# A change to a kernel

A Trainium2 kernel in raw Bass. Each change is traced through the code before it is run; then its result is given, and at the end why.

## The inputs

The reference program's inputs, by name, type and shape:

~~~text
L0_attn_x: float32 [2, 2048, 256]
L0_attn_query_proj: float32 [16, 16, 256]
L0_attn_key_proj: float32 [16, 16, 256]
L0_attn_value_proj: float32 [16, 64, 256]
L0_attn_output_proj: float32 [256, 16, 64]
L0_ffn_w_gate: float32 [704, 256]
L0_ffn_w_up: float32 [704, 256]
L0_ffn_w_down: float32 [256, 704]
L0_c: float32 [2, 256]
L0_wmod: float32 [256, 1536]
~~~

## The kernel

This version passes the check below. Parts that the changes do not touch are left out, as marked.

~~~python
import concourse.bass as bass
from concourse import mybir
from contextlib import ExitStack
F32 = mybir.dt.float32
F16 = mybir.dt.float16
BF16 = mybir.dt.bfloat16
I32 = mybir.dt.int32
F32R = mybir.dt.float32r
ALU = mybir.AluOpType
ACT = mybir.ActivationFunctionType
AX = mybir.AxisListType
B, N, D, H, VD, F = 2, 2048, 256, 16, 64, 704
HV = H * VD
P = 128
NT = N // P
EPS = 1e-5
BELOW_ONE = 1.0 - 2.0 ** -24
SNAP = 1.5 * 2.0 ** 22
EXPONENT = 0x7F800000
SQUARE = (2.0 ** 23 / 12.0) ** 0.5
FLOOR = 5461.0 * 1024.0
LEAST = 1e-30
GROUP = 4
NG = NT // GROUP
JT = H * NT
JG = JT // GROUP
UNITS = 2 * JT
LAG = 7
ERING = 8
EARLY = 9
FCH = 6
TILES = B * NT
QUADS = TILES // GROUP
V_AT, E_AT = 98272, 163808
WV_AT, WO_AT, OST_AT, VP_AT, WGU_AT, WQ_AT, WK_AT = 90080, 81888, 73696, 67552, 56288, 54240, 52192
HI_AT, ST_AT = 48096, 35808
class Tally:
    def __init__(self, sem, step=1):
        self.sem, self.step = sem, step
    def past(self, k):
        return self.sem, self.step * (k + 1)
class Own:
    def __init__(self, sem):
        self.sem, self.n = sem, 0
    def next(self):
        self.n += 1
        return self.sem, self.n
# ... lines 48 to 57 left out
        table, last = {}, [None] * 4
        for use, q in order:
# ... lines 60 to 64 left out
def adaln_block(nc, x, cT, wmod, wq, wk, wv, wo, wgu, wd, out):
    ctx = ExitStack()
    with ctx:
        def sb(name, shape, dt=F32):
            return ctx.enter_context(nc.sbuf_tensor(name, shape, dt))
        def place(name, shape, at, dt=F32):
            return nc.alloc_sbuf_tensor_at(name, shape, dt, offset=at)
        def tally(name, step=1):
            return Tally(ctx.enter_context(nc.semaphore(name)), step)
        def own(name):
            return Own(ctx.enter_context(nc.semaphore(name)))
        pe, act, dve, pool, sp = nc.tensor, nc.scalar, nc.vector, nc.gpsimd, nc.sync
        qk_d = nc.dram_tensor("qk_parts", [B, 2, 2, 256, N], F16).ap()
        o_d = nc.dram_tensor("o_heads", [B, 2, HV, N], F32).ap()
        rows_d = nc.dram_tensor("mod_rows", [4, B, D], F32).ap()
# ... lines 80 to 101 left out
        ost = place("ost", [P, 1024], OST_AT)
        ost_hi = place("ost_hi", [P, 1024], OST_AT + 4096, F32R)
        vp = place("vp", [P, 3, GROUP, 2, VD], VP_AT)
        nm = sb("nm", [P, 4, GROUP, 2])
        ssum = sb("ssum", [P, 4, GROUP, 2])
        dlt = sb("dlt", [P, 4, GROUP, 2])
        cor = sb("cor", [P, 4, GROUP, 2])
# ... lines 109 to 126 left out
        slot = [ctx.enter_context(nc.psum_tensor(f"slot{i}", [P, 1024], F32)) for i in range(3)]
        acc = ctx.enter_context(nc.psum_tensor("acc", [P, 1024], F32))
        quarter = [slot[2][:, 0:512], slot[2][:, 512:1024], acc[:, 0:512], acc[:, 512:1024]]
        def region(tensor, at, *shape):
            size = 1
            for s in shape:
                size *= s
            v = tensor[:, at:at + size]
            if len(shape) == 2:
                return v.rearrange("p (a b) -> p a b", b=shape[1])
            if len(shape) == 3:
                return v.rearrange("p (a b c) -> p a b c", b=shape[1], c=shape[2])
            return v
        def blocks(ap):
            return ap.rearrange("p (a b) -> p a b", b=16)
        def wide(ap, nb):
            return ap.unsqueeze(2).to_broadcast([P, nb, 16])
# ... lines 144 to 160 left out
        xn_r = region(e_sb, 0, NG, GROUP, D)
        part_r = [e_sb[:, at:at + 2048].bitcast(F16).rearrange("p (r a n) -> p r a n", r=4, a=2) for at in (8192, 10240)]
        wsq = [region(e_sb, 12288, 2, 256), region(e_sb, 12800, 2, 256)]
        x_t = x.rearrange("(b t p) d -> b p t d", p=P, t=NT)
        out_t = out.rearrange("(t p) d -> t p d", p=P)
        wm_d = wmod.rearrange("(k p) n -> p k n", p=P)
        v_v = v_sb[:, :].rearrange("p (t n) -> p t n", n=HV)
        e_v = e_sb[:, :].rearrange("p (r n) -> p r n", n=N)
        o_r = place("o_r", [P, 2, 2, 8, 256], V_AT, F32R)
        upper = place("upper", [P, 8, HV], V_AT + 8192 * 4, F32R)
# ... lines 171 to 192 left out
        tp = slot[2]
        proj = [slot[i][:, 0:D] for i in range(3)] + [acc[:, 0:D]] * (TILES - 3)
        def down_at(i):
            return acc[:, 512:512 + D] if i + 1 < TILES else acc[:, 0:D]
        def mix_range(i):
            return 0 if 0 <= i - 3 < TILES else F, F + D if 0 <= i - 1 < TILES else F
        got_c, got_mod, got_mod2 = tally("got_c", 16), tally("got_mod", 16), tally("got_mod2", 16)
        got_qkw, got_wv, got_wo = tally("got_qkw", 32), tally("got_wv", 16), tally("got_wo", 16)
# ... lines 201 to 203 left out
        stack_in = [tally(f"stack_in{s}", 128) for s in range(2)]
        o_out = tally("o_out", 64)
        o_in = [tally(f"o_in{s}", 32) for s in range(2)]
        x_in = [tally(f"x_in{s}", 16) for s in range(2)]
        out_out = [tally(f"out_out{s}", 16) for s in range(3)]
        made_ident, made_half, rstd_made, wv_low = tally("made_ident"), tally("made_half"), tally("rstd_made"), tally("wv_low")
        diff_made, vp_made = tally("diff_made"), tally("vp_made")
        wsq_made, root_made = tally("wsq_made"), tally("root_made")
        wo_split, wd_folded, spread = tally("wo_split"), tally("wd_folded"), tally("spread")
        head_split = tally("head_split")
        input_made, in_scaled, hid_scaled = tally("input_made"), tally("in_scaled"), tally("hid_scaled")
        pool_own = own("pool_own")
        c_exp, wqk_high, wv_high, tok_out = tally("c_exp"), tally("wqk_high"), tally("wv_high"), tally("tok_out")
        part_high, v_act, gu_turned = tally("part_high"), tally("v_act"), tally("gu_turned")
        dn_turned, exped, cor_made, took_high = tally("dn_turned"), tally("exped"), tally("cor_made"), tally("took_high")
        wgu_high, wdb_high, xq_high, hq_high = tally("wgu_high"), tally("wdb_high"), tally("xq_high"), tally("hq_high")
        silu_made, mix_squared, zx_made = tally("silu_made"), tally("mix_squared"), tally("zx_made")
        c_silu, mod_cols, xn_made, var_made = tally("c_silu"), tally("mod_cols"), tally("xn_made"), tally("var_made")
        part_low, wqk_low, tok_low, v_dve = tally("part_low"), tally("wqk_low"), tally("tok_low"), tally("v_dve")
        most_made, ratio_made, even_made = tally("most_made"), tally("ratio_made"), tally("even_made")
        lines_made = tally("lines_made")
        rows_read, rows_made, gu_quant, dn_quant = tally("rows_read"), tally("rows_made"), tally("gu_quant"), tally("dn_quant")
        maxed, took_low = tally("maxed"), tally("took_low")
        wgu_low, wdb_low, x2_made, moments = tally("wgu_low"), tally("wdb_low"), tally("x2_made"), tally("moments")
        var2_made, hid_mul, out_made = tally("var2_made"), tally("hid_mul"), tally("out_made")
        mix_normal, mix_added, mix_snapped = tally("mix_normal"), tally("mix_added"), tally("mix_snapped")
        xq_low, hq_low = tally("xq_low"), tally("hq_low")
        dve_own = own("dve_own")
        mod_mm, rows_mm, tok_turned, qk_mm = tally("mod_mm"), tally("rows_mm"), tally("tok_turned"), tally("qk_mm")
        v_mm, gu_turn, dn_turn, scored = tally("v_mm"), tally("gu_turn"), tally("dn_turn"), tally("scored")
        half_attended = tally("half_attended")
        attended, bound_mm, proj_mm, x_turned = tally("attended"), tally("bound_mm"), tally("proj_mm"), tally("x_turned")
        gate_mm, up_mm, h_turned, down_mm = tally("gate_mm"), tally("up_mm"), tally("h_turned"), tally("down_mm")
        rstd2_made = tally("rstd2_made")
        uses, last_uses = bank_uses()
        def values_copied(b, i, c):
            if i < EARLY:
                return v_act.past(b * (NT + EARLY) + 2 * i + c)
            return v_dve.past(b * (NT - EARLY) + i - EARLY) if c else v_act.past(b * (NT + EARLY) + EARLY + i)
        def quarter_read(use):
            kind, n = use
            if kind == "qk":
                return part_low.past(n)
            if kind == "v":
                tile, c = divmod(n, 2)
                return values_copied(*divmod(tile, NT), c)
            if kind == "rows":
                return rows_read.past(n)
            if kind == "gu":
                return gu_turned.past(n)
            return dn_turned.past((0, 2, 3, 5)[n])
        def quarter_of(b, kind, n):
            return quarter[uses[b][kind, n][0]]
        def normalised(b, g):
            return xn_made.past(b * NG + g)
        def load_x(b, g):
            sp.dma_start(x_v[:, g * GROUP:(g + 1) * GROUP, :],
                         x_t[b][:, g * GROUP:(g + 1) * GROUP, :]).then_inc(got_x[g].sem, 16)
        def load_qk_weights():
            sp.dma_start(wq_s[:, :, :], wq.rearrange("(k p) n -> p k n", p=P)).then_inc(got_qkw.sem, 16)
            sp.dma_start(wk_s[:, :, :], wk.rearrange("(k p) n -> p k n", p=P)).then_inc(got_qkw.sem, 16)
        def load_stack(b, h):
            s = h % 2
            if h >= 2:
                sp.wait_ge(*scored.past(b * UNITS + 2 * ((h - 2) * NT + NT - 1) + 1))
            rows = slice(h * 16, h * 16 + 16)
            q, k = qk_d[b, 0, :, rows, :], qk_d[b, 1, :, rows, :]
            odd = q.rearrange("a r (f c n) -> c a r f n", c=2, n=512)
            for c in range(2):
                for t in range(2):
                    at = c * 64 + t * 32
                    sp.dma_start(stq[at:at + 32, s, :].rearrange("p (f n) -> p f n", n=512),
                                 odd[c]).then_inc(stack_in[s].sem, 16)
                    sp.dma_start(stk[at:at + 32, s, :], k[t:t + 1].to_broadcast([2, 16, N])).then_inc(stack_in[s].sem, 16)
        def store_head(b, h):
            sp.wait_ge(*head_split.past(4 * (b * H + h) + 3))
            for part, src in enumerate((ost_hi[:, :].bitcast(F32), ost[:, :])):
                for half in range(2):
                    sp.dma_start(o_d[b, part, h * VD:(h + 1) * VD, half * 1024:(half + 1) * 1024],
                                 src[half * VD:(half + 1) * VD, :]).then_inc(o_out.sem, 16)
        def load_heads(u):
            b, r = divmod(u, NT // 2)
            if u >= 2:
                sp.wait_ge(*proj_mm.past(2 * u - 3))
            sp.wait_ge(*o_out.past(b * H + H - 1))
            for part in range(2):
                sp.dma_start(o_r[:, u % 2, part].bitcast(F32),
                             o_d[b, part, :, r * 256:(r + 1) * 256].rearrange("(c p) n -> p c n", p=P)).then_inc(o_in[u % 2].sem, 16)
        def load_tokens(q):
            b, r = divmod(q, NG)
            if q >= 2:
                sp.wait_ge(*x2_made.past(GROUP * q - GROUP - 1))
            sp.dma_start(xi_r[q % 2], x_t[b][:, r * GROUP:(r + 1) * GROUP, :]).then_inc(x_in[q % 2].sem, 16)
        def sync_program():
# ... lines 298 to 305 left out
            for b in range(B):
                if b:
                    sp.wait_ge(*attended.past(b * JT - 1))
                    for i in range(2):
                        sp.dma_start(wd_r[i], wd[i * P:(i + 1) * P, :]).then_inc(got_wd.sem, 16)
# ... lines 311 to 325 left out
                if b == 0:
                    sp.wait_ge(*rows_made.past(0))
                    for t, v in enumerate(row_order):
                        sp.dma_start(rows_d[v], mrow[32 * t:32 * t + B, :]).then_inc(rows_out.sem, 16)
                for j in range(JT + LAG):
                    if j == NT and b == 0:
                        sp.wait_ge(*rows_out.past(0))
                        for v, t in enumerate((ga, sbr, cb1, gb)):
                            sp.dma_start(t[:, :, :], rows_d[v:v + 1].to_broadcast([P, B, D])).then_inc(got_rows.sem, 16)
                    if j == ERING and b == B - 1:
                        sp.wait_ge(*v_mm.past(2 * B * NT - 1))
                        sp.dma_start(wo_s[:, :, :], wo.rearrange("(k p) n -> p k n", p=P)).then_inc(got_wo.sem, 16)
                    if j == JT - 8 and b + 1 < B:
                        sp.wait_ge(*vp_made.past(b * JG + JG - 4))
                        for g in range(NG):
                            load_x(b + 1, g)
                    if j in (JT - 8, JT - 4) and b == B - 1:
                        q = (j - JT + 8) // 4
                        sp.wait_ge(*vp_made.past(b * JG + JG - 4 + q))
                        load_heads(q)
                    if j == JT and b == B - 1:
                        sp.wait_ge(*vp_made.past(b * JG + JG - 2))
                        for q in range(2):
                            load_tokens(q)
# ... lines 350 to 366 left out
        def products(o, pairs):
            for n, (xl, xh, wl, wh) in enumerate(pairs):
                for m, (a, w) in enumerate(((xh, wh), (xh, wl), (xl, wh))):
                    mm = pe.matmul(o, a, w, start=(n == 0 and m == 0), stop=(n == len(pairs) - 1 and m == 2))
            return mm
        def idle_turns(o, n):
            for _ in range(n):
                pe.transpose(o[:, 0:P], ident[:, :], ident[:, :])
        def turn_tokens(b, g):
            z = slot[g % 2]
            pe.wait_ge(*normalised(b, g))
            if g >= 2:
                pe.wait_ge(*tok_out.past(b * NG + g - 2))
            elif b:
                pe.wait_ge(*exped.past(b * UNITS - 1))
            elif g == 1:
                pe.wait_ge(*ratio_made.past(0))
            if b == 0 and g == 0:
                pe.wait_ge(*made_ident.past(1))
            for k in range(2):
                for i in range(GROUP):
                    mm = pe.transpose(z[:, k * 512 + i * P:k * 512 + (i + 1) * P],
                                      xn_r[:, g, i, k * P:(k + 1) * P], ident[:, :])
            mm.then_inc(tok_turned.sem)
        def take_quarter(b, kind, n):
            q, before = uses[b][kind, n]
            if before:
                pe.wait_ge(*quarter_read(before))
            elif b == 0 and q < 2:
                pe.wait_ge(*mod_cols.past(0))
            elif b and q < 2:
                pe.wait_ge(*exped.past(b * UNITS - 1))
            elif b:
                pe.wait_ge(*(took_low if q == 2 else took_high).past(b * H - 1))
            return quarter[q]
        def bounds():
            pe.wait_ge(*wsq_made.past(0))
            pe.wait_ge(*most_made.past(0))
            for o in range(2):
                for r in range(2):
                    at = 4 * o + 2 * r
                    for k in range(2):
                        mm = pe.matmul(slot[1][:, at:at + 2], wsq[o][:, k, r * P:(r + 1) * P], most[:, 0, k, :],
                                       start=(k == 0), stop=(k == 1))
            mm.then_inc(bound_mm.sem)
        def queries_keys(b, g, r):
            w_lo, w_hi = (wq_lo, wq_hi) if r < 2 else (wk_lo, wk_hi)
            rows = r % 2
            o = take_quarter(b, "qk", (b * NG + g) * 4 + r)
            products(o, [(w_lo[:, k, rows * P:(rows + 1) * P], w_hi[:, k, rows * P:(rows + 1) * P],
                          hT_lo[g][:, k, :], hT_hi[g][:, k, :]) for k in range(2)]).then_inc(qk_mm.sem)
        def values(b, i, c):
            g, m = divmod(i, GROUP)
            o = take_quarter(b, "v", 2 * (b * NT + i) + c)
            products(o, [(hT_lo[g][:, k, m * P:(m + 1) * P], hT_hi[g][:, k, m * P:(m + 1) * P],
                          wv_lo[:, k, c * 512:(c + 1) * 512], wv_hi[:, k, c * 512:(c + 1) * 512])
                         for k in range(2)]).then_inc(v_mm.sem)
        def mod_rows_pe():
            pe.wait_ge(*got_mod2.past(0))
            pe.wait_ge(*lines_made.past(0))
            o = take_quarter(0, "rows", 0)
            for k in range(2):
                for t, v in enumerate(row_order):
                    mm = pe.matmul(o[32 * t:32 * t + 32, 0:D], lines[:, k].rearrange("p a b -> p (a b)"),
                                   wm[:, k, 512 + v * D:512 + (v + 1) * D], start=(k == 0), stop=(k == 1))
            mm.then_inc(rows_mm.sem)
        def turn_gate_up():
            pe.wait_ge(*gu_quant.past(1))
            for n in range(6):
                k, lo = n // 3, n % 3 * 4
                o = take_quarter(0, "gu", n)
                for j in range(min(4, 11 - lo)):
                    mm = pe.transpose(o[:, j * P:(j + 1) * P], wgu_r[:, lo + j, k * P:(k + 1) * P], ident[:, :])
                mm.then_inc(gu_turn.sem)
        def turn_down():
            pe.wait_ge(*dn_quant.past(1))
            for n in range(4):
                dt, lo, m = n // 2, (0, 4)[n % 2], (4, 2)[n % 2]
                o = take_quarter(1, "dn", n)
                for j in range(m):
                    w = min(P, F - (lo + j) * P)
                    mm = pe.transpose(o[0:w, j * P:(j + 1) * P],
                                      wd_r[dt][:, (lo + j) * P:(lo + j) * P + w], ident[:, :])
                mm.then_inc(dn_turn.sem)
        def prepare_pe(b):
            if b == 0:
                turn_tokens(0, 0)
                bounds()
                idle_turns(acc, 14)
            for g in range(NG):
                pe.wait_ge(*tok_low.past(b * NG + g))
# ... lines 458 to 472 left out
            if b:
                turn_down()
            else:
                turn_gate_up()
        def scores(b, j, half):
            h, i = divmod(j, NT)
            u = 2 * j + half
            s = u % 3
            if half == 0 and i == 0:
                pe.wait_ge(*stack_in[h % 2].past(b * (H // 2) + h // 2))
            if u >= 3:
                pe.wait_ge(*exped.past(b * UNITS + u - 3))
            elif s < 2:
                pe.wait_ge(*tok_out.past(b * NG + 2 + s))
            else:
                for q in range(2):
                    pe.wait_ge(*quarter_read(last_uses[b][q]))
            for c in range(2):
                for side in range(2):
                    mm = pe.matmul(slot[s][side * VD:(side + 1) * VD, c * 512:(c + 1) * 512],
                                   stk[c * 64:c * 64 + 64, h % 2, i * P + side * VD:i * P + (side + 1) * VD],
                                   stq[c * 64:c * 64 + 64, h % 2, half * 512:half * 512 + 512], start=True, stop=True)
            mm.then_inc(scored.sem)
        def attend(b, n):
            pair, step = divmod(n, 4)
            j = 2 * pair + step % 2
            last = step >= 2
            h, i = divmod(j, NT)
            g, gi = divmod(j, GROUP)
            if step == 0 and gi == 0:
                pe.wait_ge(*vp_made.past(b * JG + g))
            if step == 0 and i == 0 and h:
                pe.wait_ge(*took_low.past(b * H + h - 1))
                pe.wait_ge(*took_high.past(b * H + h - 1))
            elif step == 0 and i == 0:
                for q in range(2, 4):
                    pe.wait_ge(*quarter_read(last_uses[b][q]))
            if step == 2:
                pe.wait_ge(*half_attended.past(b * JT // 2 + pair))
            for side in range(2):
                c = (pair + last + side) % 2
                rows = slice(side * 64, side * 64 + 64)
                for half in range(2):
                    n0 = half * 1024 + c * 512
                    mm = pe.matmul(acc[half * VD:(half + 1) * VD, c * 512:(c + 1) * 512], vp[rows, g % 3, gi, half, :],
                                   e_v[rows, j % ERING, n0:n0 + 512], start=(i == 0 and not last),
                                   stop=(i == NT - 1 and last))
            if step == 1:
                mm.then_inc(half_attended.sem)
            if last:
                mm.then_inc(attended.sem)
        def project(i):
            u, r = divmod(i, 2)
            b = i // NT
            if r == 0:
                pe.wait_ge(*o_in[u % 2].past(u // 2))
            if i % NT == 0:
                pe.wait_ge(*wo_split.past(8 * b + 7))
            if i < 3:
                pe.wait_ge(*exped.past(B * UNITS - 1))
            elif i == 3:
                pe.wait_ge(*took_low.past(B * H - 1))
            else:
                pe.wait_ge(*x2_made.past(i - 1))
            products(proj[i], [(o_r[:, u % 2, 1, c, r * P:(r + 1) * P], o_r[:, u % 2, 0, c, r * P:(r + 1) * P],
                                wo_lo[b][:, c, :], wo_hi[b][:, c, :]) for c in range(8)]).then_inc(proj_mm.sem)
        def turn_x(i):
            pe.wait_ge(*in_scaled.past(i))
            if i:
                pe.wait_ge(*xq_low.past(i - 1))
            else:
                pe.wait_ge(*took_high.past(B * H - 1))
            for k in range(2):
                mm = pe.transpose(acc[:, 768 + k * P:768 + (k + 1) * P],
                                  mix_q[:, (i + 1) % 2, F + k * P:F + (k + 1) * P], ident[:, :])
            mm.then_inc(x_turned.sem)
        def down(i):
            b = i // NT
            pe.wait_ge(*hq_low.past(i))
            if i % NT == 0:
                pe.wait_ge(*wdb_low.past(b))
            if i == TILES - 1:
                pe.wait_ge(*x2_made.past(TILES - 1))
            elif i:
                pe.wait_ge(*out_made.past(i - 1))
            products(down_at(i), [(hqT_lo[:, i % 2, c, :], hqT_hi[i % 2][:, c // 2, c % 2 * P:(c % 2 + 1) * P], wdb_lo[b][:, c, :],
                                            wdb_hi[b][:, c, :]) for c in range(FCH)]).then_inc(down_mm.sem)
        def turn_h(i):
            pe.wait_ge(*hid_scaled.past(i))
            if i:
                pe.wait_ge(*hq_low.past(i - 1))
            else:
                pe.wait_ge(*x2_made.past(2))
            for c in range(FCH):
                mm = pe.transpose(tp[:, c * P:(c + 1) * P], mix_q[:, (i + 3) % 2, c * P:(c + 1) * P], ident[:, :])
            mm.then_inc(h_turned.sem)
        def gate_up(i):
            pe.wait_ge(*xq_low.past(i))
            if i:
                pe.wait_ge(*hid_mul.past(i - 1))
                pe.wait_ge(*silu_made.past(i - 1))
            else:
                pe.wait_ge(*wgu_low.past(1))
                pe.wait_ge(*x2_made.past(1))
            for w in range(2):
                for c in range(2):
                    n0 = w * F + c * 352
                    mm = products(gu[w][:, c * 512:c * 512 + 352],
                                  [(xqT_lo[:, i % 2, k, :], xqT_hi[:, i % 2, k, :], wgu_lo[:, k, n0:n0 + 352],
                                    wgu_hi[k][:, n0:n0 + 352]) for k in range(2)])
                mm.then_inc((up_mm if w else gate_mm).sem)
        def tensor_program():
            pe.wait_ge(*made_ident.past(1))
            idle_turns(acc, 26)
            pe.wait_ge(*got_mod.past(0))
            pe.wait_ge(*c_silu.past(0))
            for j in range(4):
                for k in range(2):
                    mm = pe.matmul(slot[2][:, 2 * j:2 * j + 2], wm[:, k, j * P:(j + 1) * P], sc4[:, 1, k, :],
                                   start=(k == 0), stop=(k == 1))
            mm.then_inc(mod_mm.sem)
            idle_turns(acc, 6)
            for b in range(B):
                prepare_pe(b)
                for j in range(JT + LAG):
                    if j == JT + 3 and b == B - 1:
                        project(0)
                        project(1)
                    jv = j - LAG
                    begins = jv > 0 and jv % NT == 0
                    for half in range(2):
                        if j < JT:
                            scores(b, j, half)
                        if jv >= 0 and not begins:
                            attend(b, 2 * jv + half)
                    if begins:
                        attend(b, 2 * jv)
                        attend(b, 2 * jv + 1)
                    if j < NT - EARLY:
                        for c in range(2):
                            values(b, EARLY + j, c)
                    if b + 1 < B and j in (JT + 3, JT + 5):
                        turn_tokens(b + 1, (j - JT) // 2 - 1)
            project(2)
            for i in range(2, TILES + 4):
                if i <= TILES + 1:
                    turn_x(i - 2)
                if 4 <= i <= TILES + 2:
                    turn_h(i - 4)
                if i == TILES + 2:
                    pe.wait_ge(*hid_mul.past(TILES - 1))
                    idle_turns(slot[0], 30)
                    turn_h(TILES - 1)
                if i + 1 < TILES:
                    project(i + 1)
                if i <= TILES + 1:
                    gate_up(i - 2)
                if i >= 4:
                    down(i - 4)
        def high(dst, src):
            return act.copy(dst, src)
        def take_tokens(b, g):
            z = slot[g % 2]
            act.wait_ge(*tok_turned.past(b * NG + g))
            if b == 0 and g == 0:
                act.wait_ge(*mod_cols.past(0))
            if b and g < 2:
                act.wait_ge(*attended.past(b * JT - 6 + g))
            for dst in (hT[g], hT_hi[g]):
                for k in range(2):
                    ins = act.activation(dst[:, k, :], z[:, k * 512:(k + 1) * 512], ACT.Identity,
                                         bias=sa[:, k, b:b + 1], scale=a1[:, k, b:b + 1])
            ins.then_inc(tok_out.sem)
        def part_act(b, g, r):
            n = (b * NG + g) * 4 + r
            act.wait_ge(*qk_mm.past(n))
            if g >= 2 or b:
                act.wait_ge(*part_out[g % 2][r].past((b * NG + g) // 2 - 1))
            if n == 0:
                act.wait_ge(*even_made.past(0))
            act.activation(part_r[g % 2][:, r, 0, :], quarter_of(b, "qk", n), ACT.Copy,
                           scale=even[:, r // 2, r % 2, b:b + 1]).then_inc(part_high.sem)
        def take_values_act(b, i):
            if i == 0:
                act.wait_ge(*normalised(b, NG - 1))
            if b == 0 and i == 4:
                act.wait_ge(*rows_mm.past(0))
            if b == 0 and i == 10:
                act.wait_ge(*rows_made.past(0))
            if b == 0 and i == 12:
                act.wait_ge(*rows_out.past(0))
            for c in range(2 if i < EARLY else 1):
                n = 2 * (b * NT + i) + c
                act.wait_ge(*v_mm.past(n))
                act.copy(v_sb[:, i * HV + c * 512:i * HV + (c + 1) * 512], quarter_of(b, "v", n)).then_inc(v_act.sem)
        def prepare_act(b):
            if b == 0:
# ... lines 670 to 674 left out
                take_tokens(0, 0)
            else:
                act.wait_ge(*attended.past(b * JT - 1))
            for g in range(NG):
                for r in range(4):
# ... lines 680 to 689 left out
            if b == 0:
                for n in range(6):
                    k, lo = n // 3, n % 3 * 4
                    m = min(4, 11 - lo)
                    act.wait_ge(*gu_turn.past(n))
                    act.copy(wguT[:, k, lo * P:(lo + m) * P], quarter_of(b, "gu", n)[:, 0:m * P]).then_inc(gu_turned.sem)
            else:
                for n in range(4):
                    dt, lo = n // 2, (0, 4)[n % 2]
                    o = quarter_of(b, "dn", n)
                    act.wait_ge(*dn_turn.past(n))
                    for j, r, c in ((0, P, 4),) if lo == 0 else ((0, P, 1), (1, VD, 1)):
                        act.copy(wdT[0:r, lo + j:lo + j + c, dt * P:(dt + 1) * P],
                                 o[0:r, j * P:(j + c) * P].rearrange("p (a b) -> p a b", b=P)).then_inc(dn_turned.sem)
        def exponent(b, j, half):
            g, i = divmod(j, GROUP)
            u = 2 * j + half
            act.wait_ge(*maxed.past(b * UNITS + u))
            if half == 0 and j >= ERING:
                act.wait_ge(*attended.past(b * JT + j - ERING))
            act.activation(e_v[:, j % ERING, half * 1024:(half + 1) * 1024], slot[u % 3][:, :], ACT.Exp,
                           bias=nm[:, g % 4, i, half:half + 1], accum_out=ssum[:, g % 4, i, half:half + 1]).then_inc(exped.sem)
        def attend_act(b):
            act.wait_ge(*v_mm.past(2 * (b * NT + EARLY) - 1))
            for p in range(2):
                for r in range(4):
                    act.wait_ge(*part_out[p][r].past(b * NG // 2 + 1))
            for j in range(JT + LAG):
                jv = j - LAG
                if j == ERING - 2:
                    act.wait_ge(*v_mm.past(2 * (b * NT + 3 * GROUP) - 1))
                if j == ERING - 1:
                    act.wait_ge(*v_mm.past(2 * (b * NT + NT) - 1))
                if b + 1 < B and j in (JT + 4, JT + 6):
                    take_tokens(b + 1, (j - JT) // 2 - 2)
                for half in range(2):
                    if half == 1 and jv >= 0 and jv % NT == NT - 1:
                        h = jv // NT
                        act.wait_ge(*attended.past(b * JT + jv))
                        if b * H + h >= 1:
                            act.wait_ge(*o_out.past(b * H + h - 1))
                        act.copy(ost[:, 512:1024], acc[:, 512:1024]).then_inc(took_high.sem)
                    if j < JT:
                        exponent(b, j, half)
                    if half == 0 and j < NT - EARLY:
                        take_values_act(b, EARLY + j)
                    if half == 0 and j % GROUP == 0 and GROUP <= j <= JT:
                        g = j // GROUP - 1
                        act.wait_ge(*diff_made.past(b * JG + g))
                        act.activation(cor[:, g % 4], dlt[:, g % 4], ACT.Exp).then_inc(cor_made.sem)
                if j == JT + 2 and b == B - 1:
                    act.wait_ge(*vp_made.past(B * JG - 1))
                    for k in range(2):
                        high(wgu_hi[k][:, :], wguT[:, k, :]).then_inc(wgu_high.sem)
                    stretch(0)
                    square(1)
                    stretch(1)
        def split_down_act(b):
            act.wait_ge(*wd_folded.past(b * FCH + FCH - 1))
            high(wdb_hi[b][:, :, :], wdb[b][:, :, :]).then_inc(wdb_high.sem)
        def square(i):
            lo, hi = mix_range(i)
            act.wait_ge(*mix_normal.past(i - 1))
            act.activation(mix_sq[:, lo:hi], mix_n[:, lo:hi], ACT.Square, scale=SQUARE).then_inc(mix_squared.sem)
        def stretch(i):
            act.wait_ge(*rstd2_made.past(i))
            if i:
                act.wait_ge(*input_made.past(i - 1))
            act.activation(zx, x2_r[:, i % 7, :], ACT.Identity, bias=shift[:, i % 2:i % 2 + 1],
                           scale=rstd[:, i % 2, 0:1]).then_inc(zx_made.sem)
        def take_x(i):
            act.wait_ge(*x_turned.past(i))
            if i >= 2:
                act.wait_ge(*up_mm.past(i - 2))
            high(xqT_hi[:, i % 2].rearrange("p a b -> p (a b)"), acc[:, 768:1024]).then_inc(xq_high.sem)
        def take_h(i):
            act.wait_ge(*h_turned.past(i))
            if i >= 2:
                act.wait_ge(*down_mm.past(i - 2))
            high(hqT_hi[i % 2], tp[:, 0:768].rearrange("p (a b) -> p a b", b=D)).then_inc(hq_high.sem)
        def silu(i):
            act.wait_ge(*gate_mm.past(i))
            if i >= 2:
                act.wait_ge(*hid_mul.past(i - 2))
            act.activation(sg[:, i % 2, :].rearrange("p (a b) -> p a b", b=352),
                           gu[0][:, :].rearrange("p (a b) -> p a b", b=512)[:, :, 0:352], ACT.Silu).then_inc(silu_made.sem)
        def scalar_program():
            act.dma_start(sc4[:, 0], cT).then_inc(got_c.sem, 16)
            act.dma_start(wm[:, :, 0:512], wm_d[:, :, 0:512]).then_inc(got_mod.sem, 16)
            act.wait_ge(*got_c.past(0))
            act.activation(sc4[:, 1], sc4[:, 0], ACT.Exp, scale=-1.0).then_inc(c_exp.sem)
            for b in range(B):
                prepare_act(b)
                attend_act(b)
            act.wait_ge(*attended.past(B * JT - 1))
            for i in range(2, TILES + 4):
                if i <= TILES + 1:
# ... lines 787 to 799 left out
        def low(eng, dst, full, hi):
            return eng.tensor_tensor(dst, full, hi.bitcast(F32), ALU.subtract)
        def settle(ins):
            sem, n = dve_own.next()
            ins.then_inc(sem)
            dve.wait_ge(sem, n)
        def stats(b, g):
            dve.wait_ge(*got_x[g].past(b))
            for i in range(GROUP):
                ins = dve.bn_stats(st6[:, g, i, :], x_v[:, g * GROUP + i, :])
            settle(ins)
            for i in range(GROUP):
                ins = dve.bn_aggr(mv[:, g, i, :], st6[:, g, i, :])
            settle(ins)
            dve.tensor_scalar(ve[:, g, :], mv[:, g, :, 1], EPS, None, ALU.add).then_inc(var_made.sem)
        def normalise(b, g):
            dve.wait_ge(*rstd_made.past(b * NG + g))
            if b:
                dve.wait_ge(*attended.past(b * JT - 8 + g // 2))
            for i in range(GROUP):
                ins = dve.tensor_scalar(xn_r[:, g, i, :], x_v[:, g * GROUP + i, :], mv[:, g, i, 0:1],
                                        rstd[:, g, i:i + 1], ALU.subtract, ALU.mult)
            ins.then_inc(xn_made.sem)
        def low_tokens(b, g):
            dve.wait_ge(*tok_out.past(b * NG + g))
            low(dve, hT_lo[g][:, :, :], hT[g], hT_hi[g][:, :, :]).then_inc(tok_low.sem)
        def weight_step(b, n):
# ... lines 827 to 833 left out
            if n == 0 and b == 1:
                dve.wait_ge(*got_wd.past(0))
                dve.wait_ge(*o_out.past(H - 1))
            if s == 0:
                ins = dve.tensor_reduce(amax, blocks(src), AX.X, ALU.max, apply_absolute_value=True)
# ... lines 839 to 852 left out
            else:
                dve.tensor_tensor(blocks(src), blocks(xn), wide(scale, nb), ALU.mult).then_inc((dn_quant if b else gu_quant).sem)
                return
            settle(ins)
        def mod_rows_dve():
            o = quarter_of(0, "rows", 0)
            dve.wait_ge(*rows_mm.past(0))
            dve.tensor_copy(mrow[64:96, :], o[64:96, 0:D])
            dve.tensor_scalar(mrow[96:128, :], o[96:128, 0:D], 1.0, None, ALU.add)
            sign, size, gate, src = tmp[0:64, 0, :], tmp[0:64, 1, :], mrow[0:64, :], o[0:64, 0:D]
            settle(dve.tensor_scalar(sign, src, 0.0, 2.0, ALU.is_ge, ALU.mult))
            dve.scalar_tensor_tensor(size, sign, -1.0, src, ALU.add, ALU.mult).then_inc(rows_read.sem)
            dve.wait_ge(*rows_read.past(0))
            settle(dve.tensor_scalar(size, size, 0.25, None, ALU.max))
            dve.scalar_tensor_tensor(gate, sign, -1.0, size, ALU.add, ALU.mult).then_inc(rows_made.sem)
        def level():
            dve.wait_ge(*bound_mm.past(0))
            settle(dve.tensor_scalar(bound[:, :, :, :], slot[1][:, 0:8].rearrange("p (o r b) -> p o r b", r=2, b=B),
                                     LEAST, None, ALU.max))
            settle(dve.reciprocal(even[:, 1], bound[:, 1]))
            dve.tensor_tensor(bound[:, 0], bound[:, 0], even[:, 1], ALU.mult).then_inc(ratio_made.sem)
            dve.wait_ge(*root_made.past(0))
            settle(dve.tensor_scalar(bound[:, 0].bitcast(I32), bound[:, 1].bitcast(I32), EXPONENT, None, ALU.bitwise_and))
            dve.reciprocal(even[:, 1], bound[:, 0])
            dve.tensor_scalar(even[:, 0], bound[:, 0], 0.25, None, ALU.mult).then_inc(even_made.sem)
            dve.wait_ge(*even_made.past(0))
        def part_dve(b, g, r):
            n = (b * NG + g) * 4 + r
            dve.wait_ge(*part_high.past(n))
            dve.scalar_tensor_tensor(part_r[g % 2][:, r, 1, :], quarter_of(b, "qk", n), even[:, r // 2, r % 2, b:b + 1],
                                     part_r[g % 2][:, r, 0, :], ALU.mult, ALU.subtract).then_inc(part_low.sem)
        def take_values_dve(b, i):
            tile = b * NT + i
            dve.wait_ge(*v_mm.past(2 * tile + 1))
            if b == 0 and i == 12:
                dve.wait_ge(*rows_out.past(0))
            if b == 0 and i == 13:
                dve.wait_ge(*gu_turn.past(5))
            if b and i == 10:
                dve.wait_ge(*dn_turn.past(3))
            dve.tensor_copy(v_sb[:, i * HV + 512:(i + 1) * HV], quarter_of(b, "v", 2 * tile + 1)).then_inc(v_dve.sem)
        def prepare_dve(b):
            if b == 0:
# ... lines 896 to 903 left out
                stats(0, 2)
            step = 0
            for g in range(NG):
                for r in range(4):
# ... lines 908 to 910 left out
                        low_tokens(0, 1)
                        stats(0, 3)
                    if b == 0 and g == 0 and r == 3:
                        normalise(0, 3)
                    if b == 0 and g == NG - 1:
                        weight_step(b, step)
                        step += 1
                if g + 2 < NG:
                    low_tokens(b, g + 2)
            for s in range(step, 18):
                if b == 0 and s == 13:
                    mod_rows_dve()
                weight_step(b, s)
        def maximum(b, j, half):
            g, i = divmod(j, GROUP)
            u = 2 * j + half
            dve.wait_ge(*scored.past(b * UNITS + u))
            dve.tensor_reduce(nm[:, g % 4, i, half:half + 1], slot[u % 3][:, :], AX.X, ALU.max, negate=True).then_inc(maxed.sem)
        def attend_dve(b):
            for j in range(JT + LAG):
                jv = j - LAG
                for half in range(2):
                    if j < JT:
                        maximum(b, j, half)
                if jv >= 0 and jv % NT == NT - 1:
                    h = jv // NT
                    dve.wait_ge(*attended.past(b * JT + jv))
                    if b * H + h >= 1:
                        dve.wait_ge(*o_out.past(b * H + h - 1))
                    dve.tensor_copy(ost[:, 0:512], acc[:, 0:512]).then_inc(took_low.sem)
                if j < NT - EARLY:
                    take_values_dve(b, EARLY + j)
                if j == JT + 2 and b + 1 < B:
                    stats(b + 1, 0)
                    stats(b + 1, 1)
                    normalise(b + 1, 0)
                    normalise(b + 1, 1)
                    stats(b + 1, 2)
                    low_tokens(b + 1, 0)
                    stats(b + 1, 3)
                    normalise(b + 1, 2)
                if j == JT + 6 and b + 1 < B:
                    low_tokens(b + 1, 1)
                    normalise(b + 1, 3)
                if j == JT + 2 and b == B - 1:
                    dve.wait_ge(*wgu_high.past(1))
                    dve.wait_ge(*attended.past(B * JT - 5))
                    dve.wait_ge(*got_rows.past(0))
                    for i in range(2):
                        token_moments(i)
                        low(dve, wgu_lo[:, i, :], wguT[:, i, :], wgu_hi[i][:, :]).then_inc(wgu_low.sem)
                    mix_normalise(1)
                    mix_snap(1)
        def token_moments(i):
            q, r = divmod(i, GROUP)
            x2 = x2_r[:, i % 7, :]
            dve.wait_ge(*proj_mm.past(i))
# ... lines 968 to 976 left out
        def hidden_product(i):
            dve.wait_ge(*up_mm.past(i))
            dve.wait_ge(*silu_made.past(i))
            dve.tensor_tensor(mix[:, 0:F].rearrange("p (a b) -> p a b", b=352),
                              sg[:, i % 2, :].rearrange("p (a b) -> p a b", b=352),
                              gu[1][:, :].rearrange("p (a b) -> p a b", b=512)[:, :, 0:352], ALU.mult).then_inc(hid_mul.sem)
# ... lines 983 to 999 left out
        def mix_snap(i):
            lo, hi = mix_range(i)
            dve.wait_ge(*mix_squared.past(i - 1))
            dve.scalar_tensor_tensor(mix_n[:, lo:hi], mix_sq[:, lo:hi], FLOOR, mix_n[:, lo:hi],
                                     ALU.add, ALU.add).then_inc(mix_added.sem)
            dve.wait_ge(*mix_added.past(i - 1))
            dve.scalar_tensor_tensor(mix_n[:, lo:hi], mix_sq[:, lo:hi], FLOOR, mix_n[:, lo:hi],
                                     ALU.add, ALU.subtract, reverse1=True).then_inc(mix_snapped.sem)
        def low_x(i):
            dve.wait_ge(*xq_high.past(i))
            low(dve, xqT_lo[:, i % 2].rearrange("p a b -> p (a b)"), acc[:, 768:1024],
                xqT_hi[:, i % 2].rearrange("p a b -> p (a b)")).then_inc(xq_low.sem)
        def low_h(i):
            dve.wait_ge(*hq_high.past(i))
            low(dve, hqT_lo[:, i % 2].rearrange("p (a c) b -> p a (c b)", a=3), tp[:, 0:768].rearrange("p (a b) -> p a b", b=D),
                hqT_hi[i % 2]).then_inc(hq_low.sem)
        def finish(i):
            dve.wait_ge(*down_mm.past(i))
            if i >= 3:
                dve.wait_ge(*out_out[i % 3].past(i // 3 - 1))
            dve.tensor_tensor(outb[:, i % 3, :], x2_r[:, i % 7, :], down_at(i), ALU.add).then_inc(out_made.sem)
        def split_down_dve(b):
            dve.wait_ge(*wdb_high.past(b))
            low(dve, wdb_lo[b][:, :, :], wdb[b][:, :, :], wdb_hi[b][:, :, :]).then_inc(wdb_low.sem)
# ... lines 1024 to 1065 left out
        def inverse_root(b, g):
            pool.wait_ge(*var_made.past(b * NG + g))
            if b == 0 and g == 0:
                pool.wait_ge(*made_half.past(0))
            pool.tensor_tensor(rstd[:, g, :], ve[:, g, :], mhalf[:, :], ALU.pow).then_inc(rstd_made.sem)
        def fold_wo(b, c):
            if b == 0 and c == 0:
                pool.wait_ge(*got_wo.past(0))
                pool.wait_ge(*got_rows.past(0))
            w = wo_s if b else wo_x
            sem, n = pool_own.next()
            pool.tensor_tensor(w[:, c, :], wo_s[:, c, :], ga[:, b, :], ALU.mult).then_inc(sem)
            pool.wait_ge(sem, n)
            sem, n = pool_own.next()
            pool.tensor_copy(wo_hi[b][:, c, :], w[:, c, :]).then_inc(sem)
            pool.wait_ge(sem, n)
            low(pool, wo_lo[b][:, c, :], w[:, c, :], wo_hi[b][:, c, :]).then_inc(wo_split.sem)
        def split_head(b, h, p):
            if p == 0:
                pool.wait_ge(*took_low.past(b * H + h))
                pool.wait_ge(*took_high.past(b * H + h))
            part = slice(p * 256, (p + 1) * 256)
            sem, n = pool_own.next()
            pool.tensor_copy(ost_hi[:, part], ost[:, part]).then_inc(sem)
            pool.wait_ge(sem, n)
            low(pool, ost[:, part].bitcast(F32R), ost[:, part], ost_hi[:, part]).then_inc(head_split.sem)
        def fold_wd(b, c):
            if b == 0 and c == 0:
                pool.wait_ge(*dn_turned.past(5))
            pool.tensor_tensor(wdb[b][:, c, :], wdT[:, c, :], gb[:, b, :], ALU.mult).then_inc(wd_folded.sem)
        def prepare_pool(b):
            if b == 0:
                inverse_root(0, 1)
                pool.wait_ge(*ratio_made.past(0))
                pool.tensor_tensor(bound[:, 1], bound[:, 0], quarter4[:, :, :], ALU.pow).then_inc(root_made.sem)
                for g in range(2, NG):
                    inverse_root(b, g)
                pool.wait_ge(*wv_high.past(0))
                for k in range(2):
                    for c in range(0, HV, 256):
                        ins = low(pool, wv_lo[:, k, c:c + 256], wv_s[:, k, c:c + 256], wv_hi[:, k, c:c + 256])
                ins.then_inc(wv_low.sem)
        def attend_pool(b):
            for j in range(JT + LAG):
                g = j // GROUP - 1
                s = g % 4
                if j % GROUP == 0 and GROUP <= j <= JT:
                    pool.wait_ge(*cor_made.past(b * JG + g))
                    sem, n = pool_own.next()
                    pool.tensor_tensor(wsum[:, s], cor[:, s], ssum[:, s], ALU.mult).then_inc(sem)
                    pool.wait_ge(sem, n)
                    sem, n = pool_own.next()
# ... lines 1118 to 1127 left out
                    if g >= 3:
                        pool.wait_ge(*attended.past(b * JT + GROUP * (g - 3) + GROUP - 1))
                    if h == 0:
                        for c in range(2):
                            pool.wait_ge(*values_copied(b, i0 + GROUP - 1, c))
                    if g == 0:
                        pool.wait_ge(*(dn_quant if b else gu_quant).past(1))
                    pool.tensor_tensor(
                        vp[:, g % 3],
                        v_v[:, i0:i0 + GROUP, h * VD:(h + 1) * VD].unsqueeze(2).to_broadcast([P, GROUP, 2, VD]),
                        fac[:, s].unsqueeze(3).to_broadcast([P, GROUP, 2, VD]), ALU.mult).then_inc(vp_made.sem)
                if j % GROUP == GROUP - 1 and j < JT:
                    g, s = j // GROUP, j // GROUP % 4
                    pool.wait_ge(*maxed.past(b * UNITS + 2 * j + 1))
                    if g >= 4:
                        pool.wait_ge(*cor_made.past(b * JG + g - 4))
                    pool.tensor_tensor(dlt[:, s, :, 0], nm[:, s, :, 1], nm[:, s, :, 0], ALU.subtract)
                    sem, n = pool_own.next()
                    pool.tensor_tensor(dlt[:, s, :, 1], nm[:, s, :, 0], nm[:, s, :, 1], ALU.subtract).then_inc(sem)
                    pool.wait_ge(sem, n)
                    pool.tensor_scalar(dlt[:, s], dlt[:, s], 0.0, None, ALU.min).then_inc(diff_made.sem)
                if j == JT + 2 and b + 1 < B:
                    for g in range(NG):
# ... lines 1151 to 1182 left out
        def spread_input(i):
            pool.wait_ge(*zx_made.past(i))
            pool.tensor_tensor(zx, zx, cb1[:, i // NT, :], ALU.mult).then_inc(spread.sem)
            pool.wait_ge(*spread.past(i))
            if i:
                pool.wait_ge(*mix_normal.past(i - 1))
            pool.tensor_tensor(mix[:, F:F + D], zx, sbr[:, i // NT, :], ALU.add).then_inc(input_made.sem)
# ... lines 1190 to 1202 left out
        def gpsimd_program():
# ... lines 1204 to 1214 left out
            for b in range(B):
                prepare_pool(b)
                attend_pool(b)
            pool.wait_ge(*attended.past(B * JT - 1))
            inverse_root2(2)
            for i in range(2, TILES + 3):
# ... lines 1221 to 1234 left out
_OUT = (B * N, D)
def kernel(**inputs):
# ... lines 1237 to 1254 left out
    for name, v in laid.items():
        v = _np.ascontiguousarray(v)
        arrays[f"in_{name}"] = v
        args.append(nc.dram_tensor(f"in_{name}", v.shape, _mybir.dt.from_np(v.dtype), kind="ExternalInput").ap())
    args.append(nc.dram_tensor("out_0", _OUT, _mybir.dt.float32, kind="ExternalOutput").ap())
# ... lines 1260 to 1263 left out
~~~

## The check

Each version is built for the chip and then run in the instruction-level simulator with its race detector on. The run must end, and the outputs must be finite and agree with the reference within bounds. A version can fail by a data race, a semaphore race, a deadlock, NaN or inf, wrong values, a read of memory that it has not written, or a refusal by the build. The simulator fills memory that was never written with NaN and refuses most reads of bytes that still belong to an earlier tile.

## Change 1, to the kernel above

~~~diff
--- before.py
+++ after.py
@@ -231,7 +231,7 @@
         dve_own = own("dve_own")
         mod_mm, rows_mm, tok_turned, qk_mm = tally("mod_mm"), tally("rows_mm"), tally("tok_turned"), tally("qk_mm")
         v_mm, gu_turn, dn_turn, scored = tally("v_mm"), tally("gu_turn"), tally("dn_turn"), tally("scored")
-        half_attended = tally("half_attended")
+        half_attended, front_attended = tally("half_attended"), tally("front_attended")
         attended, bound_mm, proj_mm, x_turned = tally("attended"), tally("bound_mm"), tally("proj_mm"), tally("x_turned")
         gate_mm, up_mm, h_turned, down_mm = tally("gate_mm"), tally("up_mm"), tally("h_turned"), tally("down_mm")
         rstd2_made = tally("rstd2_made")
@@ -521,6 +521,30 @@
                 mm.then_inc(half_attended.sem)
             if last:
                 mm.then_inc(attended.sem)
+        def attend_part(b, n, part):
+            pair, step = divmod(n, 4)
+            j = 2 * pair + step % 2
+            last = step >= 2
+            h, i = divmod(j, NT)
+            g, gi = divmod(j, GROUP)
+            if step == 2 and part == 0:
+                pe.wait_ge(*front_attended.past(b * H + h))
+            if step == 2 and part == 1:
+                pe.wait_ge(*half_attended.past(b * JT // 2 + pair))
+            for side in range(2):
+                c = (pair + last + side) % 2
+                rows = slice(side * 64, side * 64 + 64)
+                at = c * 512 + part * 256
+                for half in range(2):
+                    n0 = half * 1024 + at
+                    mm = pe.matmul(acc[half * VD:(half + 1) * VD, at:at + 256], vp[rows, g % 3, gi, half, :],
+                                   e_v[rows, j % ERING, n0:n0 + 256], start=False, stop=(i == NT - 1 and last))
+            if step == 1 and part == 0:
+                mm.then_inc(front_attended.sem)
+            if step == 1 and part == 1:
+                mm.then_inc(half_attended.sem)
+            if last and part == 1:
+                mm.then_inc(attended.sem)
         def project(i):
             u, r = divmod(i, 2)
             b = i // NT
@@ -598,16 +622,21 @@
                     if j == JT + 3 and b == B - 1:
                         project(0)
                         project(1)
-                    jv = j - LAG
-                    begins = jv > 0 and jv % NT == 0
                     for half in range(2):
+                        n = 2 * (j - LAG) + half
+                        left = 2 * NT - 1 - n % (2 * NT)
                         if j < JT:
                             scores(b, j, half)
-                        if jv >= 0 and not begins:
-                            attend(b, 2 * jv + half)
-                    if begins:
-                        attend(b, 2 * jv)
-                        attend(b, 2 * jv + 1)
+                        if n < 0 or left == 0:
+                            continue
+                        if left in (1, 2, 3):
+                            attend_part(b, n, 1)
+                        else:
+                            attend(b, n)
+                        if left in (2, 3, 4):
+                            attend_part(b, n + 1, 0)
+                        if left == 1:
+                            attend(b, n + 1)
                     if j < NT - EARLY:
                         for c in range(2):
                             values(b, EARLY + j, c)
@@ -723,20 +752,20 @@
                 if b + 1 < B and j in (JT + 4, JT + 6):
                     take_tokens(b + 1, (j - JT) // 2 - 2)
                 for half in range(2):
-                    if half == 1 and jv >= 0 and jv % NT == NT - 1:
+                    if half == 0 and jv >= 0 and jv % NT == NT - 1:
                         h = jv // NT
                         act.wait_ge(*attended.past(b * JT + jv))
                         if b * H + h >= 1:
                             act.wait_ge(*o_out.past(b * H + h - 1))
                         act.copy(ost[:, 512:1024], acc[:, 512:1024]).then_inc(took_high.sem)
+                    if half == 0 and j % GROUP == 0 and GROUP <= j <= JT:
+                        g = j // GROUP - 1
+                        act.wait_ge(*diff_made.past(b * JG + g))
+                        act.activation(cor[:, g % 4], dlt[:, g % 4], ACT.Exp).then_inc(cor_made.sem)
                     if j < JT:
                         exponent(b, j, half)
                     if half == 0 and j < NT - EARLY:
                         take_values_act(b, EARLY + j)
-                    if half == 0 and j % GROUP == 0 and GROUP <= j <= JT:
-                        g = j // GROUP - 1
-                        act.wait_ge(*diff_made.past(b * JG + g))
-                        act.activation(cor[:, g % 4], dlt[:, g % 4], ACT.Exp).then_inc(cor_made.sem)
                 if j == JT + 2 and b == B - 1:
                     act.wait_ge(*vp_made.past(B * JG - 1))
                     for k in range(2):
@@ -932,12 +961,12 @@
                 for half in range(2):
                     if j < JT:
                         maximum(b, j, half)
-                if jv >= 0 and jv % NT == NT - 1:
-                    h = jv // NT
-                    dve.wait_ge(*attended.past(b * JT + jv))
-                    if b * H + h >= 1:
-                        dve.wait_ge(*o_out.past(b * H + h - 1))
-                    dve.tensor_copy(ost[:, 0:512], acc[:, 0:512]).then_inc(took_low.sem)
+                    if half == 0 and jv >= 0 and jv % NT == NT - 1:
+                        h = jv // NT
+                        dve.wait_ge(*attended.past(b * JT + jv))
+                        if b * H + h >= 1:
+                            dve.wait_ge(*o_out.past(b * H + h - 1))
+                        dve.tensor_copy(ost[:, 0:512], acc[:, 0:512]).then_inc(took_low.sem)
                 if j < NT - EARLY:
                     take_values_dve(b, EARLY + j)
                 if j == JT + 2 and b + 1 < B:
~~~

### Trace

1. The hunks in order.
 - Semaphores: adds tally `front_attended`.
 - PE helper: adds `attend_part(b, n, part)`, 256-column matmuls into `acc`, reading `vp` and `e_v`, and incrementing `front_attended`, `half_attended` and `attended`.
 - PE loop: drops `jv`/`begins`. It uses `n = 2*(j-LAG)+half` and `left`, and splits the tail of each head.
 - ACT: the `acc[:, 512:1024]` copy moves from half 1 to half 0. The `cor` activation moves ahead of `exponent` and of `take_values_act`.
 - DVE: the `acc[:, 0:512]` copy moves inside the half loop, after `maximum(b, j, 0)`.

2. Does the new loop run each n once? A head has 32 values.
 - n%32=27, left 4: `attend(27)`, `attend_part(28,0)`.
 - n%32=28, left 3: part (28,1), then (29,0).
 - n%32=29, left 2: (29,1), then (30,0).
 - n%32=30, left 1: (30,1), then `attend(31)`.
 - n%32=31, left 0: `continue`, after its scores.
 Every n is covered, and n=0..26 go through plain `attend`. The last head is the same: n=510 arrives at j=262=JT+6, the last trip.

3. Waits and flags of the split steps. For n=28, i=14 and gi=2, so the `vp_made` and `took` waits of `attend` (gi==0, i==0) would not have applied. n=31 has step 3, which has no own wait in `attend`. `start=False` matches i=14 and 15. The stop flag falls on step 3, i=15, as before. Nothing is lost here.

4. Do the counts hold? `half_attended` is incremented once per pair, at step 1 part 1 for the split pair. `front_attended` is incremented once per head, and the wait `past(b*H+h)` wants b*H+h+1, made by (29,0) of that head. `attended` is incremented by (30,1) for i=14 and by `attend(31)` for i=15, two per pair. Every count agrees, and each producer is issued before its wait on PE.

5. Are the early reads of `e_v` ready? (28,0) is issued at j=20, half 1, after `scores(20,1)`, u=41, which waited `exped` 38, that is j=19. It reads i=14. At the tail of a batch, `vp_made` for group 63 follows `cor_made(63)`, which ACT issues after `exponent(255,1)`. These reads are covered. The ring slot of i=14 is released by `attended` on (30,1), which is issued after (30,0), and matmuls complete in program order by the Trainium skill's TensorE page.

6. Can the moved copies deadlock? Head 0 has jv=15, j=22. ACT waits `attended.past(15)` before `exponent(22,0)`. PE raises it after `scores(22,0)`, u=44, which needs `exped` 41, j=20. ACT has already issued that. DVE waits after `maximum(22,0)`, and `scores(22,0)` comes first on PE. Next, `attend(32)` follows `scores(23,0)` (u=46, needs `exped` 43) and waits both `took` values. These copies need only `attended` and the `o_out` of the head before. PE is not waited on in a circle by the printed lines.

7. Does moving `cor` close a cycle? At j=4g+4 ACT waits `diff_made(g)`, which Pool makes after `maxed` of j=4g+3 half 1. Those scores need `exped` only up to three units back. Pool's preceding `vp_made(g-1)` needs `cor_made(g-1)` and `attended` of 4g-13, both earlier. For g=0, Pool needs `maxed` 7, before ACT's `exponent(4,0)`. `values_copied` for g=3 needs i=15, copied at ACT j=6, while Pool asks at j=16. The middle of `attend_pool` is left out. The `ssum` values of group g are written by exponents up to 4g+3, still ahead of the `cor` instruction. The wait is stronger for later `exponent` writes, not weaker.

8. Do the copies meet PE in `acc`? DVE reads bank 0 and ACT reads bank 1 of `acc` after `attended` for i=15, the last matmul of the head. The next head's first `attend` waits `took_low` and `took_high`. No matmul into `acc` is in flight, because left 0 skips. Closed for these engines.

9. What does the half wait protect? In `attend`, `rows = slice(side*64, ...)` makes side 0 and side 1 different row tiles (K=64), and `c = (pair + last + side) % 2` gives each its own bank. From step 1 to step 2 the assignment swaps. From step 3 of one pair to step 0 of the next it does not: pair+1+side both times. So step 2 is the only place where a bank changes row tile, and `half_attended` stands there.

10. The same place in the split pair, pair 7 of head 0. After `scores(21,1)` PE issues (29,1): step 1, last False. Side 0 (rows 0:64) writes bank (7+0)%2=1, columns 768:1024. Side 1 (rows 64:128) writes bank 0, columns 256:512. Directly after comes (30,0): step 2, last True. Side 0 (rows 0:64) writes bank (7+1+0)%2=0, columns 0:256. Side 1 (rows 64:128) writes bank 1, columns 512:768.

11. Is (29,1) finished before (30,0) writes? The only wait is `pe.wait_ge(*front_attended.past(b * H + h))`, incremented by (29,0), which precedes `scores(21,1)`. It says nothing of (29,1). `half_attended`, raised by (29,1), is waited for in (30,1), after (30,0). So the row-64 matmuls of (29,1) into bank 0 and the row-0 matmuls of (30,0) into bank 0 have no completion wait between them. Both use `half` 0 and 1, so they cover the same partition quadrants.

12. Do the disjoint columns (256:512 against 0:256) save it? The same-column pairs are ordered: (29,0) to (30,0) by `front_attended`, (29,1) to (30,1) by `half_attended`. No sum element is touched twice without order. But the Trainium skill's PSUM page says different row tiles cannot access the same PSUM bank at the same time and that software must synchronise them. It reports a collision error for two TensorE writes from different row tiles into one bank and quadrant. Queue order is no defence, since tiles of different row groups run concurrently. Bank, not column, is the unit, so the split leaves a bank conflict.

13. Does it occur elsewhere? (28,0), (28,1), (29,0) and (29,1) share one assignment. (30,0), (30,1) and 31 share the swapped one. `scores` keeps c as row tile and as bank, in other tensors. Only the crossing (29,1) to (30,0) is open, once per head, 32 times in all.

14. Weighing. Counts, flags, ring reuse, the moved copies and the moved `cor` close on the printed lines. The one open fault is the unordered row-tile writes into one bank of `acc`, present in program order at every head's end. What remains doubtful is whether the detector judges by bank or by bytes; by bytes the version would pass. The forecast is a PSUM bank conflict reported as a race.

Verdict before the run: it fails with a data race (chance of passing: 35 in 100).

### Result

The version failed with a data race.

~~~text
PsumBankConflict: PSUM bank conflict (core 0): PE WRITE(acc) and the earlier PE WRITE(acc) both use PSUM bank 6, partitions 0-31, and nothing orders them: the earlier instruction is PE instruction #715 and engine PE is only synchronized with PE instructions through #708. PSUM collision: two Tensor Engine matmuls from different row tiles (stationary operands at SBUF partitions 64 and 0, tiling mode 64x64) write the same PSUM bank quadrant (partitions 0-63 and 0-63) without ordering. The PE array runs different row tiles of one tiling mode concurrently; on trn2 this is NRT error 1004 (PSUM_COLLISION) at 4 or more fp32 columns per matmul and silently wrong sums at 1-2 columns.
Prior Instruction I-1673 :  PE Matmult out=[dt.float32@acc_set+256:[[1024, 64], [1, 256]]] in=[dt.float32@e_sb_50_set+1063168:[[16384, 64], [1, 256]], dt.float32@vp_62_set+98688:[[1536, 64], [1, 64]]] start_tensor_calc=False stop_tensor_calc=False tile_size=(64, 64) tile_position=(64, 0) 
Current Instruction I-1676 :  PE Matmult wait:S[front_attended]>=1 out=[dt.float32@acc_set:[[1024, 64], [1, 256]]] in=[dt.float32@e_sb_50_set+12288:[[16384, 64], [1, 256]], dt.float32@vp_62_set+256:[[1536, 64], [1, 64]]] start_tensor_calc=False stop_tensor_calc=False tile_size=(64, 64) tile_position=(0, 0) 
~~~

## Trying a fix

Steps 10 and 11 found this: #715 is in (29,1), at `acc` column 256 from partition 64; the current write is in (30,0), at column 0 from partition 0, both in bank 6. Parts must follow banks, so that `front_attended` covers every earlier bank-0 write without a wait for (29,1).

~~~diff
--- before.py
+++ after.py
@@ -532,12 +532,11 @@
             if step == 2 and part == 1:
                 pe.wait_ge(*half_attended.past(b * JT // 2 + pair))
-            for side in range(2):
-                c = (pair + last + side) % 2
-                rows = slice(side * 64, side * 64 + 64)
-                at = c * 512 + part * 256
-                for half in range(2):
-                    n0 = half * 1024 + at
-                    mm = pe.matmul(acc[half * VD:(half + 1) * VD, at:at + 256], vp[rows, g % 3, gi, half, :],
-                                   e_v[rows, j % ERING, n0:n0 + 256], start=False, stop=(i == NT - 1 and last))
+            side = (pair + last + part) % 2
+            rows = slice(side * 64, side * 64 + 64)
+            at = part * 512
+            for half in range(2):
+                n0 = half * 1024 + at
+                mm = pe.matmul(acc[half * VD:(half + 1) * VD, at:at + 512], vp[rows, g % 3, gi, half, :],
+                               e_v[rows, j % ERING, n0:n0 + 512], start=False, stop=(i == NT - 1 and last))
             if step == 1 and part == 0:
                 mm.then_inc(front_attended.sem)
~~~

Part 0 now writes only bank 0 and part 1 only bank 1. (30,0) waits for (29,0), and (30,1) waits for (29,1), the last users of their banks. Both parts together still cover two sides and 1024 columns, and the increments stay on the same steps. The remaining risk is a second fault from the moved copies or early reads, hidden by this first stop; the printed waits appear to cover them. Chance of passing: 88 in 100.

The patched version passed the check.

The passing run confirms that the order holds with parts cut by bank, and that the moved copies and the earlier `cor` hide no second fault; none of these was run alone, nor was the patched version run on a chip. The patch cures the fault. It gives up the 256-column split and, within each part, the pairing of two row tiles in different banks. No other place needs mending.

## Why change 1 failed

The deciding rule, in the Trainium skill's PSUM page and the message, is that writes from different row tiles of one tiling mode must be ordered per bank and quadrant. Before the change, step 2 of `attend` waited `half_attended` for all of step 1 before any write. A chip would be harmed: PE runs different row tiles concurrently, and both sources give error 1004 at 4 or more fp32 columns, where here there are 256.

The trace in hindsight. The forecast was right. Steps 9 to 12 decided it and hold: step 10 gives the banks and columns of the message, and step 11 names the missing wait.

The recounts hold too: u=41 waits `exped` 38, u=44 waits 41, u=46 waits 43, n=510 falls at j=262, and B*H gives 32 crossings.

The doubt in step 14, bank or bytes, is settled: the checker judges by bank and quadrant. Step 7 rested partly on the left-out middle of `attend_pool`. The first run stopped at the conflict and could not test the deadlock closings of step 6, nor those of step 7 for the later groups. The patched version keeps the moved copies and the early `cor` and ran to the end, which bears those closings out.

To carry over. When a matmul step is split by columns and its completion wait is split with it, check at each change of stationary row tile that every earlier write from another row tile to that PSUM bank and quadrant has been waited for, not just those to the same columns.
